# A change to a kernel

A Trainium2 kernel in raw Bass. Each change is traced through the code before it is run; then its result is given, and at the end why.

## The inputs

From the reference program:

~~~python
kernel_name = 'mk_xattn_ffn_d2_seqx_r4_8c0225'
~~~

The reference program's inputs, by name, type and shape:

~~~text
x: float32 [8, 256, 512]
ctx_512: float32 [8, 256, 128]
L0_xattn_Wq: float32 [512, 512]
L0_xattn_Wkv_expand: float32 [1024, 128]
L0_xattn_Wout: float32 [512, 512]
L0_ffn_W1: float32 [2048, 512]
L0_ffn_W2: float32 [512, 2048]
L1_xattn_Wq: float32 [2048, 512]
L1_xattn_w_kc_q: float32 [16, 128, 384]
L1_xattn_w_kc_kv: float32 [16, 128, 128]
L1_xattn_W_qr: float32 [16, 384, 64]
L1_xattn_W_kr: float32 [16, 128, 64]
L1_xattn_Wo: float32 [512, 2048]
L1_ffn_router_w: float32 [8, 512]
L1_ffn_down_w: float32 [8, 16, 512]
L1_ffn_up_w: float32 [8, 512, 16]
~~~

## The kernel

This version passes the check below. Parts that the changes do not touch are left out, as marked.

~~~python
from contextlib import ExitStack
import concourse.bass as bass
from concourse import mybir
F32 = mybir.dt.float32
F32R = mybir.dt.float32r
BF16 = mybir.dt.bfloat16
U32 = mybir.dt.uint32
ALU = mybir.AluOpType
ACT = mybir.ActivationFunctionType
AX = mybir.AxisListType
P = 128
B, S, D = 8, 256, 512
TPB = S // P
TILES = B * TPB
DC = D // P
CTX = 128
DMA = 16
EPS = 1e-5
H0, HD0 = 16, 32
GROUPS = H0 // 4
F = 2048
FC = F // P
# ... lines 23 to 25 left out
E, EI = 8, 16
G = E * EI
def products(pe, out, pairs, start=True, stop=True):
    last = None
# ... lines 30 to 32 left out
        last = pe.matmul(out, lh, rh, start=False, stop=stop and n == len(pairs) - 1)
    return last
def f32(ap):
    return ap.bitcast(F32)
# ... lines 37 to 44 left out
    def sb(self, name, shape, dt=F32):
        return self.stack.enter_context(self.nc.sbuf_tensor(f"{self.phase}_{name}", shape, dt))
    def ps(self, name, shape, dt=F32):
        return self.stack.enter_context(self.nc.psum_tensor(f"{self.phase}_{name}", shape, dt))
    def sem(self, name):
        return self.stack.enter_context(self.nc.semaphore(f"{self.phase}_{name}"))
    def block(self):
        return self.nc.Block()
class Store:
# ... lines 54 to 56 left out
        memory.sb("store", [P, units * self.UNIT // 4])
    def place(self, name, start, shape, dt=F32):
        return self.nc.alloc_sbuf_tensor_at(name, shape, dt, offset=self.offset + start * self.UNIT)[:]
def tile_stats(dve, x_tile, stats, mean_var):
    dve.bn_stats(stats, x_tile)
    dve.drain()
    return dve.bn_aggr(mean_var, stats)
def inverse_deviations(nc, phase, mv, rstd, loads=(), scale=1.0):
    with Memory(nc, phase) as m:
        var = m.sb("var", [P, TILES])
        dev = m.sb("dev", [P, TILES])
        sq = m.sb("sq", [P, TILES])
        var_ready, dev_ready = m.sem("var_ready"), m.sem("dev_ready")
        with m.block() as block:
            @block.sync
            def _(sp):
                for dst, src, arrived in loads:
                    sp.dma_start(dst, src).then_inc(arrived, DMA)
            @block.vector
            def _(dve):
                dve.tensor_scalar(var[:, :], mv[:, :, 1], EPS, None, ALU.add).then_inc(var_ready, 1)
                dve.wait_ge(dev_ready, 1)
                dve.reciprocal(rstd[:, :], dev[:, :])
                dve.drain()
                dve.tensor_tensor(sq[:, :], rstd[:, :], rstd[:, :], ALU.mult)
                dve.drain()
                dve.tensor_tensor(sq[:, :], sq[:, :], var[:, :], ALU.mult)
                dve.drain()
                dve.tensor_scalar(sq[:, :], sq[:, :], -0.5 * scale, 1.5 * scale, ALU.mult, ALU.add)
                dve.drain()
                dve.tensor_tensor(rstd[:, :], rstd[:, :], sq[:, :], ALU.mult)
            @block.scalar
            def _(act):
                act.wait_ge(var_ready, 1)
                act.activation(dev[:, :], var[:, :], ACT.Sqrt).then_inc(dev_ready, 1)
STEPS0 = [["S0", "lnt0+", "pv2'", "T3'", "proj0"],
# ... lines 93 to 112 stand in the diff
                    yield part, own, i
def layer0_attention(nc, io, X, mv, rstd, ident, identb, store, w1_raw, w1_in):
    SCALE = float(HD0) ** -0.5
    with Memory(nc, "a") as m:
        wq_h, wq_l, wo_h, wo_l = (store.place(name, at, [P, DC, D], F32R)
# ... lines 118 to 173 stand in the diff
        V = [store.place(f"V0_{i}", at, [P, TPB, D]) for i, at in enumerate((27, 18))]
        neg_max, sums, inv = (m.sb(n, [P, 2, 2, 2]) for n in ("neg_max", "sums", "inv"))
        probs = [m.sb(f"probs{i}", [P, 4, 3 * P]) for i in range(2)]
        pT = m.sb("pT", [P, 4, 3 * P])
        c_h, c_l = m.sb("c_h", [P, 4, S], F32R), m.sb("c_l", [P, 4, S], F32R)
        stats = m.sb("stats", [P, TPB, 6])
        s = m.ps("s", [P, 4, D])
        work = [m.ps(f"work{i}", [P, D]) for i in range(BANKS0)]
        ctx_in, ctx_hi, ctx_lo = m.sem("ctx_in"), m.sem("ctx_hi"), m.sem("ctx_lo")
        y_ready, y_turned, y_hi, y_lo = (m.sem(n) for n in ("y_ready", "y_turned", "y_hi", "y_lo"))
# ... lines 184 to 189 left out
        steps = [step for step in steps_of_layer0()]
        pieces = [step for step in steps if step[0] != "S"]
        bank_of = {piece: n % BANKS0 for n, piece in enumerate(pieces)}
        held_by = {piece: pieces[n - BANKS0] for n, piece in enumerate(pieces) if n >= BANKS0}
# ... lines 194 to 203 stand in the diff
                    if piece in held_by:
                        kind, b, i = held_by[piece]
                        slot = b * 4 + i
                        if kind == "lnt":
                            pe.wait_ge(y_lo, b * TPB + i + 1)
                        elif kind == "proj":
                            pe.wait_ge(proj_lo, slot + 1)
                        elif kind == "v":
                            pe.wait_ge(v_moved, b * TPB + i + 1)
                        elif kind == "pv":
                            pe.wait_ge(c_lo, slot + 1)
                        elif kind == "out":
                            pe.wait_ge(added, b * TPB + i + 1)
                        elif kind == "TX":
                            pe.wait_ge(k1_copied, slot + 1)
                        else:
                            pe.wait_ge(k0_copied, 2 * slot + (1 if kind == "TY" else 2))
                    return work[bank_of[piece]]
# ... lines 222 to 227 stand in the diff
                        out, tok, keys = slice(t * P, t * P + width), slice(t * P, (t + 1) * P), slice(0, width)
                        for n, (q, k) in enumerate(((qk_l, qk_h), (qk_h, qk_l), (qk_h, qk_h))):
                            for h in range(4):
                                rows = slice(32 * h, 32 * h + 32)
                                pe.matmul(s[:, h, out], q[rows, 0, i, tok], k[rows, 1, i, keys], start=t == 0 and n == 0,
                                          stop=False, tile_position=(32 * h, 0))
                    for h in range(4):
                        pe.matmul(s[:, h, 0:P], identb[:, :], maskb[:, :], start=False, stop=False)
# ... lines 236 to 242 stand in the diff
                def project(b, i, out):
                    h, l, ch, cl = yT_h[b % 2], yT_l[b % 2], cT_h[b % 2], cT_l[b % 2]
# ... lines 245 to 256 stand in the diff
                def turn_probs(kind, b, i, out):
                    slot = b * 4 + i
                    pe.wait_ge(normed, 2 * slot + (1 if kind == "TY" else 2))
                    if kind == "TX":
                        for h in range(4):
                            last = pe.transpose(out[:, h * P:(h + 1) * P], probs[i % 2][:, h, 2 * P:3 * P], ident[:, :])
# ... lines 263 to 269 left out
                def weigh_values(b, i, out):
                    slot = b * 4 + i
                    if i == 0:
                        pe.wait_ge(v_moved, (b + 1) * TPB)
                    pe.wait_ge(k0_copied, 2 * slot + 2)
# ... lines 275 to 278 left out
                    pe.wait_ge(k1_copied, slot + 1)
                    for h in range(4):
                        head, rows = slice((4 * i + h) * HD0, (4 * i + h + 1) * HD0), slice(32 * h, 32 * h + 32)
                        last = pe.matmul(out[rows, P:S], V[b % 2][:, 1, head], pT[:, h, S:S + P], start=False, stop=True,
                                         tile_position=(0, 32 * h))
                    last.then_inc(weighted, 1)
# ... lines 285 to 290 stand in the diff
                for kind, b, i in steps:
                    if kind == "S":
                        scores(b, i)
                        continue
                    out = take_bank((kind, b, i))
# ... lines 296 to 301 left out
                    elif kind == "pv":
                        weigh_values(b, i, out)
                    elif kind == "out":
                        project_out(b, i, out)
                    else:
# ... lines 307 to 313 stand in the diff
                    act.wait_ge(ctx_in, (b + 1) * DMA)
# ... lines 315 to 321 stand in the diff
                    act.wait_ge(y_turned, b * TPB + i + 1)
                    out = work[bank_of["lnt", b, i]]
                    act.activation(yT_h[b % 2][:, :, i * P:(i + 1) * P], out[:, :].rearrange("p (c t) -> p c t", c=DC),
                                   ACT.Copy).then_inc(y_hi, 1)
                def split_proj(b, i):
                    if not b < B:
                        return
                    act.wait_ge(projected, b * 4 + i + 1)
                    out = work[bank_of["proj", b, i]]
                    act.activation(qk_h[:, :, i, :], out[:, :].rearrange("p (a t) -> p a t", a=2), ACT.Copy).then_inc(proj_hi, 1)
                def exponentials(b, i, pair, q):
                    slot = b * 4 + i
                    if q == 0:
                        act.wait_ge(maxed, 2 * slot + pair + 1)
                        if pair == 0 and slot >= 2:
                            act.wait_ge(p_turned, 3 * (slot - 1))
# ... lines 338 to 343 left out
                def copy_probs(b, i):
                    if not 0 <= b:
                        return
                    for pair, kind in enumerate(("TY", "TZ")):
                        act.wait_ge(p_turned, 3 * (b * 4 + i) + pair + 1)
                        act.activation(pT[:, 2 * pair:2 * pair + 2, 0:S],
                                       work[bank_of[kind, b, i]][:, :].rearrange("p (h t) -> p h t", h=2), ACT.Copy
                                       ).then_inc(k0_copied, 1)
                def split_c(b, i):
                    if not 0 <= b:
# ... lines 354 to 367 stand in the diff
                        split_y(b + 2, 0)
                    exponentials(b, 0, 0, 0)
                    split_c(b - 1, 2)
                    exponentials(b, 0, 0, 1)
                    if b == 0:
                        split_proj(0, 2)
                    exponentials(b, 0, 1, 0)
                    exponentials(b, 0, 1, 1)
# ... lines 376 to 389 stand in the diff
                    exponentials(b, 2, 0, 1)
# ... lines 391 to 398 stand in the diff
                    exponentials(b, 3, 0, 1)
                    exponentials(b, 3, 1, 0)
                    exponentials(b, 3, 1, 1)
                    split_proj(b + 1, 3)
                copy_probs(B - 1, 2)
                split_c(B - 1, 2)
                copy_probs(B - 1, 3)
                split_c(B - 1, 3)
            @block.gpsimd
            def _(pool):
# ... lines 409 to 416 stand in the diff
                def normalise(b, i):
                    for pair in range(2):
                        pool.wait_ge(inverted, 2 * (b * 4 + i) + pair + 1)
                        for q in range(2):
                            p = probs[i % 2][:, 2 * pair:2 * pair + 2, q * P:(2 * q + 1) * P]
# ... lines 422 to 435 stand in the diff
                    normalise(b, 3)
            @block.vector
            def _(dve):
                def split_context(b):
# ... lines 440 to 446 stand in the diff
                    dve.wait_ge(y_hi, b * TPB + i + 1)
                    tok, out = slice(i * P, (i + 1) * P), work[bank_of["lnt", b, i]]
                    dve.tensor_tensor(yT_l[b % 2][:, :, tok], out[:, :].rearrange("p (c t) -> p c t", c=DC),
                                      f32(yT_h[b % 2][:, :, tok]), ALU.subtract).then_inc(y_lo, 1)
                def split_proj(b, i):
                    if not 0 <= b < B:
                        return
                    dve.wait_ge(proj_hi, b * 4 + i + 1)
                    out = work[bank_of["proj", b, i]]
                    dve.tensor_tensor(qk_l[:, :, i, :], out[:, :].rearrange("p (a t) -> p a t", a=2), f32(qk_h[:, :, i, :]),
                                      ALU.subtract).then_inc(proj_lo, 1)
# ... lines 458 to 464 left out
                def invert(b, i, pair):
                    if not 0 <= b:
                        return
                    slot = b * 4 + i
                    dve.wait_ge(exped, 2 * slot + pair + 1)
                    if slot > 0:
                        dve.wait_ge(normed, 2 * slot + pair - 1)
                    dve.reciprocal(inv[:, pair, :, :], sums[:, pair, :, :]).then_inc(inverted, 1)
                def copy_probs(b, i):
                    if not 0 <= b:
                        return
                    slot = b * 4 + i
                    dve.wait_ge(p_turned, 3 * slot + 3)
# ... lines 478 to 490 left out
                def add_output(b, i):
# ... lines 492 to 495 left out
                    dve.tensor_tensor(xt, xt, work[bank_of["out", b, i]][:, :], ALU.add).then_inc(added, 1)
                def new_stats(b):
                    if not 0 <= b:
                        return
                    dve.drain()
                    for i in range(TPB):
                        dve.bn_stats(stats[:, i, :], X[:, b * TPB + i, :])
# ... lines 503 to 516 stand in the diff
                    if b > 0:
                        split_proj(b, 3)
                    maxima(b, 0, 0)
                    maxima(b, 0, 1)
# ... lines 521 to 523 left out
                        copy_probs(b - 1, 3)
                    else:
                        split_proj(0, 2)
                    invert(b, 0, 0)
# ... lines 528 to 546 stand in the diff
                    invert(b, 2, 0)
                    add_output(b - 1, 1)
# ... lines 549 to 558 stand in the diff
                    invert(b, 3, 0)
                invert(B - 1, 3, 1)
                copy_probs(B - 1, 2)
                split_c(B - 1, 2)
# ... lines 563 to 567 left out
CH = 4
def quantise_weights(nc, w1_raw, w2_raw, w1, w2, mean, w1_in, w2_in):
    with Memory(nc, "bw") as w:
        raw, dst = ([a.rearrange("p c n -> p (c n)").rearrange("p (c n) -> p c n", c=CH) for a in pair]
                    for pair in ((w1_raw, w2_raw), (w1, w2)))
        part, total = w.sb("part", [P, 2, CH]), w.sb("total", [P, 2])
        ones, scale = w.sb("ones", [P, P]), w.sb("scale", [P, 2])
# ... lines 575 to 577 left out
        with w.block() as block:
            @block.gpsimd
            def _(pool):
                pool.memset(ones[:, :], 1.0).then_inc(ones_ready, 1)
            def arrived(eng, i):
                if i == 0:
                    eng.wait_ge(w1_in, DMA)
                else:
                    eng.wait_ge(w2_in, CH * DMA)
            @block.tensor
            def _(pe):
                pe.wait_ge(ones_ready, 1)
                for i in range(2):
                    pe.wait_ge(summed, i + 1)
                    pe.matmul(all_sums[:, i:i + 1], ones[:, :], total[:, i:i + 1], start=True, stop=True).then_inc(crossed, 1)
            @block.vector
            def _(dve):
                def sums(i):
# ... lines 596 to 598 left out
                    dve.drain()
                    dve.wait_ge(act_summed, i + 1)
                    dve.tensor_reduce(total[:, i:i + 1], part[:, i, :], AX.X, ALU.add).then_inc(summed, 1)
                    dve.wait_ge(crossed, i + 1)
                    dve.tensor_scalar(mean[:, i:i + 1], all_sums[:, i:i + 1], 1.0 / (F * D), 1e-5, ALU.mult, ALU.max)
                    dve.drain()
                    dve.reciprocal(scale[:, i:i + 1], mean[:, i:i + 1])
                    dve.drain()
                for i in range(2):
                    sums(i)
                    for c in range(CH):
                        dve.tensor_scalar(raw[i][:, c, :], raw[i][:, c, :], scale[:, i:i + 1], 1.0, ALU.mult, ALU.min)
                        dve.drain()
                        dve.tensor_scalar(raw[i][:, c, :], raw[i][:, c, :], -1.0, MAGIC, ALU.max, ALU.add).then_inc(rounded, 1)
# ... lines 613 to 622 left out
def layer0_feed_forward(nc, io, X, mv, rstd, identb, store, w1_raw, w1_in, ahead, ahead_in):
    with Memory(nc, "b") as m:
        w2_raw = store.place("w2_raw", 8, [P, FC, D])
        w1, w2 = store.place("w1", 18, [P, DC, F], BF16), store.place("w2", 22, [P, FC, D], BF16)
# ... lines 627 to 640 left out
        stats, new_mv = m.sb("stats", [P, 6]), m.sb("new_mv", [P, 2])
# ... lines 642 to 663 left out
        with m.block() as block:
            @block.sync
            def _(sp):
                wq, kcq, wqr, kckv = ahead
                sp.dma_start(kcq, io["kcq"].rearrange("h (c p) k -> p h c k", p=P)).then_inc(ahead_in, DMA)
                sp.dma_start(wqr, io["wqr"].rearrange("h (c p) r -> p h c r", p=P)).then_inc(ahead_in, DMA)
                sp.dma_start(wq, io["wq1"].rearrange("(h k) d -> k h d", k=P)).then_inc(ahead_in, DMA)
                sp.dma_start(kckv, io["kckv"].rearrange("h k d -> k h d")).then_inc(ahead_in, DMA)
# ... lines 672 to 707 left out
            def _(act):
                def step(t, par, at):
# ... lines 710 to 725 left out
                    if has(at, 3):
                        act.wait_ge(x_turned, t + 4)
                        act.activation(xqT[:], xT[:], ACT.Copy).then_inc(x_copied, 1)
                all_steps(act, step)
            @block.vector
            def _(dve):
                def scales(i):
                    dve.drain()
                    dve.tensor_scalar(unit[:, i:i + 1], amax[:, i:i + 1], 1e-5, 1.0 / 127.0, ALU.max, ALU.mult)
                    dve.drain()
# ... lines 736 to 746 left out
                def quantise_tokens(t, par):
# ... lines 748 to 751 left out
                    dve.drain()
# ... lines 753 to 755 left out
                    dve.drain()
                    dve.tensor_scalar(yr[:, :], y[:, :], q_scale[:, 0:1], MAGIC, ALU.mult, ALU.add)
                    dve.drain()
                    dve.tensor_scalar(xq[par][:, :], yr[:, :], -MAGIC, 127.0, ALU.add, ALU.min).then_inc(x_quant, 1)
                def quantise_hidden(t):
                    dve.wait_ge(h_rounded, t + 1)
                    after(dve, h_turned, 2 * t)
                    dve.tensor_scalar(hq[:, :], hr[:, :], -MAGIC, 127.0, ALU.add, ALU.min).then_inc(h_quant, 1)
                def new_stats(t):
                    xt = X[:, bass.ds(t, 1), :].rearrange("p a d -> p (a d)")
                    tile_stats(dve, xt, stats[:, :], new_mv[:, :])
                    dve.drain()
                    dve.tensor_copy(mv[:, bass.ds(t, 1), :].rearrange("p a d -> p (a d)"), new_mv[:, :])
                def step(t, par, at):
# ... lines 770 to 777 left out
                    else:
                        dve.drain()
# ... lines 780 to 783 left out
                dve.drain()
                new_stats(TILES - 1)
def score_weights(nc, A_h, A_l, ahead, ahead_in, ident, loads):
    with Memory(nc, "cw") as w:
        wq, kcq, wqr, _ = ahead
# ... lines 789 to 797 left out
        with w.block() as block:
            @block.sync
            def _(sp):
                for dst, src, arrived in loads[0]:
                    sp.dma_start(dst, src).then_inc(arrived, DMA)
                sp.wait_ge(midT_made, 2)
                for dst, src, arrived in loads[1]:
                    sp.dma_start(dst, src).then_inc(arrived, DMA)
            @block.tensor
            def _(pe):
                pe.wait_ge(ahead_in, 4 * DMA)
# ... lines 809 to 839 left out
            def _(act):
                for g in range(2):
                    act.wait_ge(midT_made, g + 1)
                    act.activation(midT[:, g * PB:(g + 1) * PB, :], banks[g][:, :].rearrange("p (h r) -> p h r", h=PB),
                                   ACT.Copy).then_inc(midT_moved, 1)
# ... lines 845 to 856 left out
            def _(dve):
                for n in range(2 * DC):
                    cols = slice(n // DC * D, (n // DC + 1) * D)
                    dve.wait_ge(A_hi, n + 1)
                    dve.tensor_tensor(A_l[:, n % DC, cols], turned[2 + n % 2][:, :], f32(A_h[:, n % DC, cols]),
                                      ALU.subtract).then_inc(A_lo, 1)
def value_weights(nc, io, kr_h, kr_l, VO_h, VO_l, kckv, wo, wo_in, rope_first):
    with Memory(nc, "cv") as w:
        kr = w.sb("kr", [P, H1 * R1])
        banks = [w.ps(f"bank{i}", [P, D]) for i in range(4)]
        kr_in, made, split_hi, split_lo, kr_hi = (
# ... lines 868 to 870 left out
            def _(sp):
                sp.dma_start(kr[:], io["kr"]).then_inc(kr_in, DMA)
            @block.gpsimd
            def _(pool):
                rope_first(pool)
            @block.tensor
            def _(pe):
                pe.wait_ge(wo_in, DMA)
                for h in range(H1):
                    if h >= 4:
                        pe.wait_ge(split_lo, h - 3)
                    pe.matmul(banks[h % 4][:, :], kckv[:, h, :], wo[:, h, :], start=True, stop=True).then_inc(made, 1)
            @block.scalar
            def _(act):
                act.wait_ge(kr_in, DMA)
                act.activation(kr_h[:, :], kr[:, :], ACT.Copy).then_inc(kr_hi, 1)
                for h in range(H1):
                    act.wait_ge(made, h + 1)
                    act.activation(VO_h[:, h, :], banks[h % 4][:, :], ACT.Copy).then_inc(split_hi, 1)
            @block.vector
            def _(dve):
                dve.wait_ge(kr_hi, 1)
                dve.tensor_tensor(kr_l[:, :], kr[:, :], f32(kr_h[:, :]), ALU.subtract)
                for h in range(H1):
                    dve.wait_ge(split_hi, h + 1)
                    dve.tensor_tensor(VO_l[:, h, :], banks[h % 4][:, :], f32(VO_h[:, h, :]), ALU.subtract
                                      ).then_inc(split_lo, 1)
def layer1_attention(nc, io, X, mv, rstd, ident, store, ahead, ahead_in, expert_raw, expert_in):
    with Memory(nc, "c") as m:
        A_h, A_l = (store.place(name, at, [P, DC, H1 * R1], F32R) for name, at in (("A_h", 18), ("A_l", 22)))
        VO_h, VO_l = (store.place(name, at, [P, H1, D], F32R) for name, at in (("VO_h", 0), ("VO_l", 8)))
        wo, wo_in = store.place("wo1", 8, [P, H1, D]), m.sem("wo_in")
        kr_h, kr_l = m.sb("kr_h", [P, H1 * R1], F32R), m.sb("kr_l", [P, H1 * R1], F32R)
        table = m.sb("table", [P, 4, S])
        ctx_raw = m.sb("ctx_raw", [P, 4, S])
# ... lines 906 to 908 left out
        table_in, ctx_in, kv_ready = m.sem("table_in"), m.sem("ctx_in"), m.sem("kv_ready")
# ... lines 910 to 930 left out
        own = (slice(0, R1), slice(R1, P))
# ... lines 932 to 935 left out
        stats, new_mv = m.sb("stats", [P, TPB, 6]), m.sb("new_mv", [P, TPB, 2])
# ... lines 937 to 940 left out
        y_ready = m.sem("y_ready")
# ... lines 942 to 951 left out
        def b_no(b, slot, what, last=False):
# ... lines 953 to 965 left out
        with m.block() as block:
            @block.sync
            def _(sp):
                for dst, name in zip(expert_raw, ("wd", "wu", "iota")):
                    src = io[name].rearrange("(c p) n -> p c n", p=P) if name == "wd" else io[name]
                    sp.dma_start(dst[:], src).then_inc(expert_in, DMA)
                with sp.Fori(1, B) as b:
                    sp.wait_ge(kv_ready, b)
                    sp.dma_start(ctx_raw[:], io["ctx1"][bass.ds(b, 1), :, :, :].rearrange("b p a s -> p (b a) s")
                                 ).then_inc(ctx_in, DMA)
# ... lines 976 to 986 left out
            def _(pe):
# ... lines 988 to 1040 left out
                def slots(b, par, is_first, is_last):
# ... lines 1042 to 1077 left out
            def _(act):
                def split_y(t, n):
                    bank, made, hi = ((bank_a, a_made, a_hi), (bank_b, b_made, b_hi))[t]
                    act.wait_ge(made, n + 1)
                    act.activation(yT_h[:, :, t * P:(t + 1) * P], bank[:, :].rearrange("p (c t) -> p c t", c=DC), ACT.Copy
                                   ).then_inc(hi, 1)
                def split_proj(n):
                    act.wait_ge(a_made, n + 1)
                    act.activation(qk_h[:, :], bank_a[:, :], ACT.Copy).then_inc(a_hi, 1)
                def split_context(n):
                    act.wait_ge(b_made, n + 1)
                    act.activation(c_h[:, :], bank_b[:, :], ACT.Copy).then_inc(b_hi, 1)
# ... lines 1090 to 1093 left out
                def exponentials(s, p, h):
# ... lines 1095 to 1103 left out
                def slots(b, par, is_first, is_last):
# ... lines 1105 to 1126 left out
            def _(dve):
                def normalise_y(b):
                    for t in range(TPB):
                        tile = b * TPB + t
                        dve.tensor_scalar(y[:, t, :], X[:, bass.ds(tile, 1), :].rearrange("p a d -> p (a d)"),
                                          mv[:, bass.ds(tile, 1), 0:1].rearrange("p a d -> p (a d)"),
                                          rstd[:, bass.ds(tile, 1)], ALU.subtract, ALU.mult).then_inc(y_ready, 1)
                def split_y(t, n):
                    bank, hi, free = ((bank_a, a_hi, a_free), (bank_b, b_hi, b_free))[t]
                    dve.wait_ge(hi, n + 1)
                    cols = slice(t * P, (t + 1) * P)
                    dve.tensor_tensor(yT_l[:, :, cols], bank[:, :].rearrange("p (c t) -> p c t", c=DC), f32(yT_h[:, :, cols]),
                                      ALU.subtract).then_inc(free, 1)
                def split_proj(n):
                    dve.wait_ge(a_hi, n + 1)
                    dve.tensor_tensor(qk_l[:, :], bank_a[:, :], f32(qk_h[:, :]), ALU.subtract).then_inc(a_free, 1)
                def split_context(n):
                    dve.wait_ge(b_hi, n + 1)
                    dve.tensor_tensor(c_l[:, :], bank_b[:, :], f32(c_h[:, :]), ALU.subtract).then_inc(b_free, 1)
# ... lines 1146 to 1154 left out
                def normalise(s, p):
                    dve.wait_ge(exped, s + 1)
                    dve.reciprocal(inv[:, :], sums[:, :])
                    dve.drain()
                    for i in range(4):
                        last = dve.tensor_scalar(probs[p % 2][:, i, :], probs[p % 2][:, i, :], inv[:, i:i + 1], None, ALU.mult)
                    last.then_inc(normed, 1)
# ... lines 1162 to 1171 left out
                def slots(b, par, is_first, is_last):
# ... lines 1173 to 1204 left out
def layer1_experts(nc, out_dram, X, mv, rstd, ident, expert_raw, expert_in):
    GE, WIDTH = G + E, 256
    with Memory(nc, "d") as m:
# ... lines 1208 to 1215 left out
        index_f, mask, gate = m.sb("index_f", [P, TPB, 8]), m.sb("mask", [P, TPB, E]), m.sb("gate", [P, TPB, E])
# ... lines 1217 to 1222 left out
        y_ready, turned, y_hi, y_lo = m.sem("y_ready"), m.sem("turned"), m.sem("y_hi"), m.sem("y_lo")
# ... lines 1224 to 1240 left out
        with m.block() as block:
            @block.sync
            def _(sp):
                dst = out_dram.rearrange("(t p) d -> p t d", p=P)
                with sp.Fori(0, B) as b:
                    sp.wait_ge(added, b * TPB + TPB)
                    sp.dma_start(dst[:, bass.ds(b * TPB, TPB), :], X[:, bass.ds(b * TPB, TPB), :]).then_inc(stored, DMA)
                sp.wait_ge(stored, B * DMA)
# ... lines 1249 to 1302 left out
            def _(dve):
                def normalise_y(b):
# ... lines 1305 to 1367 left out
def program(nc, io, out):
    with Memory(nc, "g") as g:
        X = g.sb("x", [P, TILES, D])
        mv = g.sb("mean_var", [P, TILES, 2])
        rstd = g.sb("rstd", [P, TILES])
        ident = g.sb("ident", [P, P])
        identb = g.sb("identb", [P, P], BF16)
        store = Store(nc, g, 28)
        w1_raw = store.place("w1_raw", 0, [P, DC, F])
        ahead = (store.place("wq1", 0, [P, H1, D]), store.place("kcq", 8, [P, H1, 3, P]),
                 store.place("wqr", 14, [P, H1, 3, R1]), store.place("kckv", 26, [P, H1, CTX]))
        w1_in, ahead_in = g.sem("w1_in"), g.sem("ahead_in")
# ... lines 1380 to 1422 left out
def kernel(**inputs):
# ... lines 1424 to 1428 left out
    io = {n: nc.dram_tensor(f"in_{n}", a.shape, mybir.dt.from_np(a.dtype), kind="ExternalInput").ap()
# ... lines 1430 to 1434 left out
~~~

## The check

Each version is built for the chip and then run in the instruction-level simulator with its race detector on. The run must end, and the outputs must be finite and agree with the reference within bounds. A version can fail by a data race, a semaphore race, a deadlock, NaN or inf, wrong values, a read of memory that it has not written, or a refusal by the build. The simulator fills memory that was never written with NaN and refuses most reads of bytes that still belong to an earlier tile.

## Change 1, to the kernel above

~~~diff
--- before.py
+++ after.py
@@ -93,20 +93,22 @@
           ["S1", "pv3'", "proj1", "out0'", "T0"],
           ["S2", "v0", "out1'", "pv0", "proj2", "T1"],
           ["S3", "lnt1+", "v1", "pv1", "proj3", "T2"]]
-BEGIN0 = ["lnt0", "lnt1", "proj0", "proj1", "lnt0+", "lnt1+"]
-FIRST0 = ["S0", "proj2'", "proj3'", "lnt0+", "v0'", "v1'", "proj0"]
+BEGIN0 = ["lnt0", "lnt1", "proj0", "proj1"]
+FIRST0 = [["S0", "proj2'", "proj3'", "lnt0~", "lnt1~", "v0'", "v1'"],
+          ["S1", "proj0", "proj1", "T0"],
+          ["S2", "v0", "pv0", "proj2", "T1"],
+          ["S3", "lnt0+", "lnt1+", "v1", "pv1", "proj3", "T2"]]
 END0 = ["pv2'", "T3'", "pv3'", "out0'", "out1'"]
 BANKS0 = 4
 def steps_of_layer0():
     for x in BEGIN0:
-        kind, i = x.rstrip("'+0123"), int(x.strip("'+")[-1])
-        yield kind, int("+" in x), i
+        yield x.rstrip("0123"), 0, int(x[-1])
     for b in range(B + 1):
-        slots = [END0] if b == B else [FIRST0] + STEPS0[1:] if b == 0 else STEPS0
+        slots = [END0] if b == B else FIRST0 if b == 0 else STEPS0
         for slot in slots:
             for x in slot:
-                kind, i = x.rstrip("'+0123"), int(x.strip("'+")[-1])
-                own = b + (1 if kind in ("proj", "v") else 0) + (2 if "+" in x else 0) - (1 if "'" in x else 0)
+                kind, i = x.rstrip("'~+0123"), int(x.strip("'~+")[-1])
+                own = b + (1 if kind in ("proj", "v") or "~" in x else 0) + (2 if "+" in x else 0) - (1 if "'" in x else 0)
                 if not 0 <= own < B:
                     continue
                 for part in (("TY", "TZ", "TX") if kind == "T" else (kind,)):
@@ -118,56 +120,22 @@
                                   for name, at in (("wq0_h", 8), ("wq0_l", 10), ("wo0_h", 14), ("wo0_l", 16)))
         wkv_h, wkv_l = store.place("wkv0_h", 12, [P, 2 * D], F32R), store.place("wkv0_l", 13, [P, 2 * D], F32R)
         maskb = m.sb("maskb", [P, P], BF16)
-        with Memory(nc, "aw") as w:
-            raw = w.sb("raw", [P, 5 * 1024])
-            identf, maskf = ident, w.sb("maskf", [P, P])
-            stats = w.sb("stats", [P, TILES, 6])
-            raws = [raw[:, 0:2048].rearrange("p (c n) -> p c n", c=DC), raw[:, 2048:3072],
-                    raw[:, 3072:5120].rearrange("p (c n) -> p c n", c=DC)]
-            x_in, w_in, c_in = [w.sem(f"x_in{g}") for g in range(TILES // 4)], [w.sem(f"w_in{i}") for i in range(3)], w.sem("c_in")
-            split_hi = w.sem("split_hi")
-            XG = 4
-            with w.block() as block:
-                @block.sync
-                def _(sp):
-                    sp.dma_start(raws[0], io["wq0"].rearrange("(c p) n -> p c n", p=P)).then_inc(w_in[0], DMA)
-                    sp.dma_start(raws[1], io["wkv0"]).then_inc(w_in[1], DMA)
-                    sp.dma_start(raws[2], io["wo0"].rearrange("(c p) n -> p c n", p=P)).then_inc(w_in[2], DMA)
-                    sp.dma_start(identf[:, :], io["ident"]).then_inc(c_in, DMA)
-                    sp.dma_start(maskf[:, :], io["mask"]).then_inc(c_in, DMA)
-                @block.gpsimd
-                def _(pool):
-                    pool.wait_ge(c_in, 2 * DMA)
-                    pool.tensor_copy(identb[:, :], identf[:, :])
-                    pool.tensor_copy(maskb[:, :], maskf[:, :])
-                @block.scalar
-                def _(act):
-                    for g in range(TILES // XG):
-                        act.dma_start(X[:, XG * g:XG * g + XG, :],
-                                      io["x"].rearrange("(t p) d -> p t d", p=P)[:, XG * g:XG * g + XG, :]
-                                      ).then_inc(x_in[g], DMA)
-                    for i, hi in enumerate((wq_h, wkv_h, wo_h)):
-                        act.wait_ge(w_in[i], DMA)
-                        act.activation(hi[:], raws[i], ACT.Copy).then_inc(split_hi, 1)
-                @block.vector
-                def _(dve):
-                    los = ((wq_h, wq_l), (wkv_h, wkv_l), (wo_h, wo_l))
-                    for g in range(TILES // XG):
-                        dve.wait_ge(x_in[g], DMA)
-                        for t in range(XG * g, XG * g + XG):
-                            dve.bn_stats(stats[:, t, :], X[:, t, :])
-                        if g < len(los):
-                            hi, lo = los[g]
-                            dve.wait_ge(split_hi, g + 1)
-                            dve.tensor_tensor(lo[:], raws[g], f32(hi[:]), ALU.subtract)
-                    dve.drain()
-                    for t in range(TILES):
-                        dve.bn_aggr(mv[:, t, :], stats[:, t, :])
-        inverse_deviations(nc, "as", mv, rstd, scale=SCALE)
+        wq_raw, wo_raw = (store.place(name, at, [P, DC, D]) for name, at in (("wq0_raw", 0), ("wo0_raw", 3)))
+        wkv_raw, maskf = store.place("wkv0_raw", 2, [P, 2 * D]), store.place("mask_raw", 5, [P, P])
+        var, dev, sq = m.sb("var", [P, TILES]), m.sb("dev", [P, TILES]), m.sb("sq", [P, TILES])
+        first_stats = m.sb("first_stats", [P, TILES, 6])
+        loads = [(0, 1), (1, 2)] + [(TPB * b, TPB * b + TPB) for b in range(1, B)]
+        groups = [(0, TPB), (TPB, 2 * TPB), (2 * TPB, TILES)]
+        x_in, wq_in = [m.sem(f"x_in{i}") for i in range(len(loads))], [m.sem(f"wq_in{c}") for c in range(DC)]
+        wkv_in, wo_in = [m.sem(f"wkv_in{i}") for i in range(2)], m.sem("wo_in")
+        ident_in, mask_in, masked = m.sem("ident_in"), m.sem("mask_in"), m.sem("masked")
+        wq_hi, wq_lo, wkv_hi, k_lo, v_lo, wo_hi, wo_lo = (
+            m.sem(n) for n in ("wq_hi", "wq_lo", "wkv_hi", "k_lo", "v_lo", "wo_hi", "wo_lo"))
+        var_ready, dev_ready, rstd_ready, y0_ready = (m.sem(n) for n in ("var_ready", "dev_ready", "rstd_ready", "y0_ready"))
         y = store.place("y0", 26, [P, TPB, D])
         yT_h = m.sb("yT_h0", [P, DC, S], F32R)[:], store.place("a_yT_h1", 19, [P, DC, S], F32R)
         yT_l = m.sb("yT_l0", [P, DC, S], F32R)[:], store.place("a_yT_l1", 20, [P, DC, S], F32R)
-        ctx_raw = m.sb("ctx_raw", [P, S])
+        ctx_raw = [m.sb(f"ctx_raw{i}", [P, S]) for i in range(2)]
         cT_h = [m.sb(f"cT_h{i}", [P, S], F32R) for i in range(2)]
         cT_l = [m.sb(f"cT_l{i}", [P, S], F32R) for i in range(2)]
         qk_h, qk_l = m.sb("qk_h", [P, 2, GROUPS, S], F32R), m.sb("qk_l", [P, 2, GROUPS, S], F32R)
@@ -194,10 +162,43 @@
         with m.block() as block:
             @block.sync
             def _(sp):
-                for b in range(B):
-                    if b > 0:
-                        sp.wait_ge(ctx_lo, b)
-                    sp.dma_start(ctx_raw[:, :], io["ctxT"][:, b * S:(b + 1) * S]).then_inc(ctx_in, DMA)
+                x_tiles = io["x"].rearrange("(t p) d -> p t d", p=P)
+                wq, wo = (io[name].rearrange("(c p) n -> p c n", p=P) for name in ("wq0", "wo0"))
+                def load_x(i):
+                    tiles = slice(*loads[i])
+                    sp.dma_start(X[:, tiles, :], x_tiles[:, tiles, :]).then_inc(x_in[i], DMA)
+                def load_context(b):
+                    if b >= 2:
+                        sp.wait_ge(ctx_lo, b - 1)
+                    sp.dma_start(ctx_raw[b % 2][:, :], io["ctxT"][:, b * S:(b + 1) * S]).then_inc(ctx_in, DMA)
+                load_x(0)
+                load_x(1)
+                sp.dma_start(ident[:, :], io["ident"]).then_inc(ident_in, DMA)
+                for c in range(DC):
+                    sp.dma_start(wq_raw[:, c, :], wq[:, c, :]).then_inc(wq_in[c], DMA)
+                load_context(0)
+                for i in range(2):
+                    half = slice(i * D, (i + 1) * D)
+                    sp.dma_start(wkv_raw[:, half], io["wkv0"][:, half]).then_inc(wkv_in[i], DMA)
+                sp.dma_start(maskf, io["mask"]).then_inc(mask_in, DMA)
+                load_x(2)
+                sp.wait_ge(ctx_in, DMA)
+                load_context(1)
+                for i in range(3, len(loads)):
+                    load_x(i)
+                sp.dma_start(wo_raw, wo).then_inc(wo_in, DMA)
+                sp.wait_ge(ctx_in, 2 * DMA)
+                load_context(2)
+                sp.wait_ge(ctx_in, 3 * DMA)
+                load_context(3)
+                sp.wait_ge(wq_lo, DC)
+                sp.wait_ge(k_lo, 1)
+                sp.wait_ge(v_lo, 1)
+                sp.wait_ge(masked, 1)
+                sp.wait_ge(wo_lo, DC)
+                sp.dma_start(w1_raw, io["w1"].rearrange("(c p) n -> p c n", p=P)).then_inc(w1_in, DMA)
+                for b in range(4, B):
+                    load_context(b)
             @block.tensor
             def _(pe):
                 def take_bank(piece):
@@ -222,6 +223,8 @@
                 def scores(b, i):
                     slot = b * 4 + i
                     pe.wait_ge(proj_lo, slot + 1)
+                    if slot == 0:
+                        pe.wait_ge(masked, 1)
                     if slot > 0:
                         pe.wait_ge(exped, 2 * slot)
                     for t, width in enumerate((P, S)):
@@ -236,7 +239,11 @@
                         last = pe.matmul(s[:, h, 2 * P:3 * P], identb[:, :], maskb[:, :], start=False, stop=True)
                     last.then_inc(scored, 1)
                 def turn_y(b, i, out):
-                    pe.wait_ge(y_ready, b * TPB + i + 1)
+                    if b == 0:
+                        pe.wait_ge(ident_in, DMA)
+                        pe.wait_ge(y0_ready, 1)
+                    else:
+                        pe.wait_ge(y_ready, (b - 1) * TPB + i + 1)
                     for c in range(DC):
                         last = pe.transpose(out[:, c * P:(c + 1) * P], y[:, i, c * P:(c + 1) * P], ident[:, :])
                     last.then_inc(y_turned, 1)
@@ -245,12 +252,17 @@
                     if i == 0:
                         pe.wait_ge(y_lo, (b + 1) * TPB)
                         pe.wait_ge(ctx_lo, b + 1)
+                    if b == 0 and i == 0:
+                        pe.wait_ge(wq_lo, DC)
+                        pe.wait_ge(k_lo, 1)
                     cols = slice(i * P, (i + 1) * P)
                     products(pe, out[:, 0:S], [(wq_h[:, c, cols], wq_l[:, c, cols], h[:, c, :], l[:, c, :])
                                                for c in range(DC)])
                     products(pe, out[:, S:2 * S], [(wkv_h[:, cols], wkv_l[:, cols], ch[:, :], cl[:, :])]).then_inc(projected, 1)
                 def values(b, i, out):
                     pe.wait_ge(ctx_lo, b + 1)
+                    if b == 0 and i == 0:
+                        pe.wait_ge(v_lo, 1)
                     tok = slice(i * P, (i + 1) * P)
                     products(pe, out[:, :], [(cT_h[b % 2][:, tok], cT_l[b % 2][:, tok], wkv_h[:, D:2 * D], wkv_l[:, D:2 * D])]
                              ).then_inc(valued, 1)
@@ -285,6 +297,8 @@
                 def project_out(b, i, out):
                     if i == 0:
                         pe.wait_ge(c_lo, (b + 1) * 4)
+                        if b == 0:
+                            pe.wait_ge(wo_lo, DC)
                     tok = slice(i * P, (i + 1) * P)
                     products(pe, out[:, :], [(c_h[:, j, tok], c_l[:, j, tok], wo_h[:, j, :], wo_l[:, j, :])
                                              for j in range(4)]).then_inc(put_out, 1)
@@ -307,7 +321,13 @@
                         turn_probs(kind, b, i, out)
             @block.scalar
             def _(act):
-                act.dma_start(w1_raw, io["w1"].rearrange("(c p) n -> p c n", p=P)).then_inc(w1_in, DMA)
+                def deviations(g):
+                    tiles = slice(*groups[g])
+                    act.wait_ge(var_ready, g + 1)
+                    act.activation(dev[:, tiles], var[:, tiles], ACT.Sqrt).then_inc(dev_ready, 1)
+                def split_wo(c):
+                    act.wait_ge(wo_in, DMA)
+                    act.activation(wo_h[:, c, :], wo_raw[:, c, :], ACT.Copy).then_inc(wo_hi, 1)
                 def split_context(b):
                     if not b < B:
                         return
@@ -315,7 +335,7 @@
                     if b >= 2:
                         act.wait_ge(projected, (b - 1) * 4)
                         act.wait_ge(valued, (b - 1) * TPB)
-                    act.activation(cT_h[b % 2][:, :], ctx_raw[:, :], ACT.Copy).then_inc(ctx_hi, 1)
+                    act.activation(cT_h[b % 2][:, :], ctx_raw[b % 2][:, :], ACT.Copy).then_inc(ctx_hi, 1)
                 def split_y(b, i):
                     if not b < B:
                         return
@@ -354,14 +374,20 @@
                         return
                     act.wait_ge(weighted, b * 4 + i + 1)
                     act.activation(c_h[:, i, :], work[bank_of["pv", b, i]][:, 0:S], ACT.Copy).then_inc(c_hi, 1)
-                split_context(0)
+                deviations(0)
+                for c in range(DC):
+                    act.wait_ge(wq_in[c], DMA)
+                    act.activation(wq_h[:, c, :], wq_raw[:, c, :], ACT.Copy).then_inc(wq_hi, 1)
                 split_y(0, 0)
                 split_y(0, 1)
-                split_context(1)
+                split_context(0)
+                for i in range(2):
+                    half = slice(i * D, (i + 1) * D)
+                    act.wait_ge(wkv_in[i], DMA)
+                    act.activation(wkv_h[:, half], wkv_raw[:, half], ACT.Copy).then_inc(wkv_hi, 1)
                 split_proj(0, 0)
                 split_proj(0, 1)
-                split_y(1, 0)
-                split_y(1, 1)
+                deviations(1)
                 for b in range(B):
                     copy_probs(b - 1, 2)
                     if b > 0:
@@ -376,14 +402,22 @@
                     copy_probs(b - 1, 3)
                     if b == 0:
                         split_proj(0, 3)
-                        split_y(b + 2, 0)
-                    split_proj(b + 1, 0)
+                        split_context(1)
+                        split_y(1, 0)
+                        split_y(1, 1)
+                    else:
+                        split_proj(b + 1, 0)
                     split_c(b - 1, 3)
                     exponentials(b, 1, 0, 0)
+                    if b == 0:
+                        split_proj(1, 0)
+                    exponentials(b, 1, 0, 1)
                     split_proj(b + 1, 1)
-                    exponentials(b, 1, 0, 1)
                     exponentials(b, 1, 1, 0)
                     exponentials(b, 1, 1, 1)
+                    if b == 0:
+                        split_wo(0)
+                        split_wo(1)
                     copy_probs(b, 0)
                     split_context(b + 2)
                     exponentials(b, 2, 0, 0)
@@ -391,8 +425,14 @@
                     exponentials(b, 2, 1, 0)
                     exponentials(b, 2, 1, 1)
                     split_c(b, 0)
+                    if b == 0:
+                        split_wo(2)
+                        split_wo(3)
+                        deviations(2)
                     split_proj(b + 1, 2)
                     copy_probs(b, 1)
+                    if b == 0:
+                        split_y(2, 0)
                     split_y(b + 2, 1)
                     exponentials(b, 3, 0, 0)
                     split_c(b, 1)
@@ -409,8 +449,7 @@
                 def normalise_y(b, i):
                     if not b < B:
                         return
-                    if b >= 1:
-                        pool.wait_ge(y_turned, (b - 1) * TPB + i + 1)
+                    pool.wait_ge(y_turned, (b - 1) * TPB + i + 1)
                     tile = b * TPB + i
                     pool.tensor_scalar(y[:, i, :], X[:, tile, :], mv[:, tile, 0:1], rstd[:, tile:tile + 1],
                                        ALU.subtract, ALU.mult).then_inc(y_ready, 1)
@@ -422,14 +461,38 @@
                             last = pool.tensor_tensor(p, p, inv[:, pair, q, :].unsqueeze(2).broadcast_to([P, 2, (q + 1) * P]),
                                                       ALU.mult)
                         last.then_inc(normed, 1)
-                for b in range(2):
-                    normalise_y(b, 0)
-                    normalise_y(b, 1)
-                normalise_y(2, 0)
-                normalise_y(2, 1)
+                def split_wo(c):
+                    pool.wait_ge(wo_hi, c + 1)
+                    pool.tensor_tensor(wo_l[:, c, :], wo_raw[:, c, :], f32(wo_h[:, c, :]), ALU.subtract).then_inc(wo_lo, 1)
+                for c in range(DC):
+                    pool.wait_ge(wq_hi, c + 1)
+                    pool.tensor_tensor(wq_l[:, c, :], wq_raw[:, c, :], f32(wq_h[:, c, :]), ALU.subtract).then_inc(wq_lo, 1)
+                pool.wait_ge(ident_in, DMA)
+                pool.tensor_copy(identb[:, :], ident[:, :])
+                pool.wait_ge(mask_in, DMA)
+                pool.tensor_copy(maskb[:, :], maskf)
+                pool.drain().then_inc(masked, 1)
+                pool.wait_ge(wkv_hi, 2)
+                pool.tensor_tensor(wkv_l[:, D:2 * D], wkv_raw[:, D:2 * D], f32(wkv_h[:, D:2 * D]), ALU.subtract).then_inc(v_lo, 1)
+                pool.wait_ge(rstd_ready, 2)
+                normalise_y(1, 0)
+                normalise_y(1, 1)
                 for b in range(B):
                     normalise(b, 0)
                     normalise(b, 1)
+                    if b == 0:
+                        split_wo(0)
+                        split_wo(1)
+                        normalise(0, 2)
+                        split_wo(2)
+                        split_wo(3)
+                        pool.wait_ge(rstd_ready, 3)
+                        normalise_y(2, 0)
+                        normalise_y(2, 1)
+                        normalise(0, 3)
+                        normalise_y(3, 0)
+                        normalise_y(3, 1)
+                        continue
                     normalise_y(b + 3, 0)
                     normalise(b, 2)
                     normalise_y(b + 3, 1)
@@ -440,7 +503,7 @@
                     if not b < B:
                         return
                     dve.wait_ge(ctx_hi, b + 1)
-                    dve.tensor_tensor(cT_l[b % 2][:, :], ctx_raw[:, :], f32(cT_h[b % 2][:, :]), ALU.subtract).then_inc(ctx_lo, 1)
+                    dve.tensor_tensor(cT_l[b % 2][:, :], ctx_raw[b % 2][:, :], f32(cT_h[b % 2][:, :]), ALU.subtract).then_inc(ctx_lo, 1)
                 def split_y(b, i):
                     if not b < B:
                         return
@@ -503,14 +566,43 @@
                     dve.drain()
                     for i in range(TPB):
                         dve.bn_aggr(mv[:, b * TPB + i, :], stats[:, i, :])
-                split_context(0)
+                def first_statistics(i):
+                    dve.wait_ge(x_in[i], DMA)
+                    for tile in range(*loads[i]):
+                        dve.bn_stats(first_stats[:, tile, :], X[:, tile, :])
+                def deviations(g):
+                    tiles = slice(*groups[g])
+                    dve.drain()
+                    for tile in range(*groups[g]):
+                        dve.bn_aggr(mv[:, tile, :], first_stats[:, tile, :])
+                    dve.drain()
+                    dve.tensor_scalar(var[:, tiles], mv[:, tiles, 1], EPS, None, ALU.add).then_inc(var_ready, 1)
+                    dve.wait_ge(dev_ready, g + 1)
+                    dve.reciprocal(rstd[:, tiles], dev[:, tiles])
+                    dve.drain()
+                    dve.tensor_tensor(sq[:, tiles], rstd[:, tiles], rstd[:, tiles], ALU.mult)
+                    dve.drain()
+                    dve.tensor_tensor(sq[:, tiles], sq[:, tiles], var[:, tiles], ALU.mult)
+                    dve.drain()
+                    dve.tensor_scalar(sq[:, tiles], sq[:, tiles], -0.5 * SCALE, 1.5 * SCALE, ALU.mult, ALU.add)
+                    dve.drain()
+                    dve.tensor_tensor(rstd[:, tiles], rstd[:, tiles], sq[:, tiles], ALU.mult)
+                    dve.drain().then_inc(rstd_ready, 1)
+                first_statistics(0)
+                first_statistics(1)
+                deviations(0)
+                for i in range(TPB):
+                    last = dve.tensor_scalar(y[:, i, :], X[:, i, :], mv[:, i, 0:1], rstd[:, i:i + 1], ALU.subtract, ALU.mult)
+                last.then_inc(y0_ready, 1)
                 split_y(0, 0)
                 split_y(0, 1)
-                split_context(1)
+                split_context(0)
+                dve.wait_ge(wkv_hi, 1)
+                dve.tensor_tensor(wkv_l[:, 0:D], wkv_raw[:, 0:D], f32(wkv_h[:, 0:D]), ALU.subtract).then_inc(k_lo, 1)
+                first_statistics(2)
                 split_proj(0, 0)
                 split_proj(0, 1)
-                split_y(1, 0)
-                split_y(1, 1)
+                deviations(1)
                 for b in range(B):
                     invert(b - 1, 3, 1)
                     copy_probs(b - 1, 2)
@@ -528,19 +620,28 @@
                     invert(b, 0, 1)
                     if b == 0:
                         split_proj(0, 3)
-                        split_y(b + 2, 0)
+                        split_context(1)
+                        split_y(1, 0)
+                        split_y(1, 1)
                         move_values(0, 0)
                         move_values(0, 1)
-                    split_proj(b + 1, 0)
+                        first_statistics(3)
+                    else:
+                        split_proj(b + 1, 0)
                     maxima(b, 1, 0)
                     split_c(b - 1, 3)
                     maxima(b, 1, 1)
+                    if b == 0:
+                        split_proj(1, 0)
                     split_proj(b + 1, 1)
                     invert(b, 1, 0)
                     add_output(b - 1, 0)
                     invert(b, 1, 1)
                     copy_probs(b, 0)
                     split_context(b + 2)
+                    if b == 0:
+                        first_statistics(4)
+                        first_statistics(5)
                     maxima(b, 2, 0)
                     move_values(b + 1, 0)
                     maxima(b, 2, 1)
@@ -549,10 +650,16 @@
                     new_stats(b - 1)
                     invert(b, 2, 1)
                     split_c(b, 0)
+                    if b == 0:
+                        for i in range(6, len(loads)):
+                            first_statistics(i)
+                        deviations(2)
                     split_proj(b + 1, 2)
                     copy_probs(b, 1)
                     maxima(b, 3, 0)
                     maxima(b, 3, 1)
+                    if b == 0:
+                        split_y(2, 0)
                     split_y(b + 2, 1)
                     move_values(b + 1, 1)
                     split_c(b, 1)
~~~

### Trace

1. Hunks in order.
- Step lists: `BEGIN0` is shortened, `FIRST0` becomes four slots and `~` marks batch b+1.
- Setup: blocks "aw" and `inverse_deviations` go. Raw weights move to store units 0 to 5, with new stats buffers, semaphores, and two `ctx_raw`.
- - SP: loads X, ident, weights, mask, contexts (`ctx_in`) and `w1_raw`.
- PE: waits on `masked`, `ident_in`, `y0_ready`, `wq_lo`, `k_lo`, `v_lo`, `wo_lo`.
- ACT: `deviations`, weight high parts, reordered batch 0.
- Pool: `wq_l`, V half of `wkv_l`, `wo_l`, identb and maskb, y from batch 1 on.
- DVE: first statistics, deviations, y of batch 0, K half of `wkv_l`, reordered batch 0.

2. Space in the store. `w1_raw` holds 4*2048*4 = 32 KiB at 0, with `w2_raw` at 8, so a unit is 4 KiB. `wq_raw` takes units 0-1, `wkv_raw` 2, `wo_raw` 3-4, mask 5. The split weights begin at 8. No overlap within this block, except with `w1_raw` itself. Does its DMA overwrite live raw data? SP waits `wq_lo` 4, `k_lo` 1, `v_lo` 1, `masked` 1 and `wo_lo` 4 first. Each low part follows its high part, so all readers have finished.

3. PE pieces by hand. lnt00, lnt01, proj00, proj01 | proj02, proj03, lnt10, lnt11 | v00, v01, proj10, proj11 | TY00, TZ00, TX00, v10 | pv00, proj12, TY01, TZ01 | TX01, lnt20, lnt21, v11 | pv01, proj13, TY02, TZ02 | TX02, then lnt30. The parser strips `~` in both places and gives `lnt0~` batch 1. Every reuse waits for its holder: lnt20 waits for proj12 (`proj_lo` 7), TY02 for lnt21 (`y_lo` 6), TY00 for v00 (`v_moved` 1).

4. Does `split_y(2, 0)` overwrite `yT_h[0]` while proj03 reads it? It waits `y_turned` 5, made by lnt20, which PE executes after proj03. The Trainium skill's tensor page says matmuls start and complete in program order. The same order covers `qk_h`: proj10 follows S0, proj11 follows S1, proj12 S2 and proj13 S3.

5. Statistics. `loads` has 9 entries: (0,1), (1,2), (2,4) to (14,16). Groups are 0-1, 2-3 and 4-15. Before `deviations(1)`, statistics 2 is taken; before `deviations(2)`, 3, 4, 5 and 6 to 8. Drains separate `bn_stats`, `bn_aggr` and the arithmetic, and `dve.drain().then_inc(rstd_ready, 1)` publishes. Pool waits 2 for batch 1 and 3 for batches 2 and 3. All covered.

6. The y counters. Batch 0 uses `y0_ready`; batch 1 waits `y_ready` 1 and 2 on PE. Pool's overwrite for batch 1 waits `y_turned` 1 and 2. The shift by one batch is consistent.

7. Can batch 0 lock up? Pool runs normalise 0 and 1, then `split_wo(0)`, needing ACT after its slot 1 exponentials; their own waits ask for scores and maxima, and slots below 2 carry no `p_turned` wait. `normalise(0, 2)` follows ACT's and DVE's slot 2. `split_wo(2)` needs ACT past `split_c(0, 0)`, hence pv00, hence v10 and `ctx_lo` 2. DVE does `split_context(1)` in slot 0, and ACT does it there too. `deviations(2)` stands before `split_proj(1, 2)` on both ACT and DVE. No cycle appears on the printed lines.

8. New operands. The pool operations touch SBUF only. PE's `identb` and `maskb` reads follow `masked`, incremented on a drain. Its reads of `wq_l`, the two `wkv_l` halves and `wo_l` follow waits at the first project, values and project_out. These all hold.

9. Context data. `load_context(b)` reuses `ctx_raw[b % 2]`, waiting `ctx_lo` b-1, the finished subtraction of batch b-2. Buffer overwrites are therefore ordered.

10. Is the count in `ctx_in` ordered as well? Load 1 follows `sp.wait_ge(ctx_in, DMA)`, load 2 follows `2 * DMA`, and load 3 follows `3 * DMA`. Those three are serial. Next comes `for b in range(4, B): load_context(b)`. Load 4 waits only `ctx_lo` 3, besides the weight waits. `ctx_lo` 3 comes from DVE's `split_context(2)`, which rests on `ctx_in` 48. Load 3 raises the semaphore from 48 to 64, and nothing so far demands 64.

11. Does a weight wait close it indirectly? `wo_lo` 4 comes from Pool after ACT's `split_wo(3)` in b = 0. ACT's wait for 64 sits in `split_context(3)`, called in b = 1. `wq_lo`, `k_lo`, `v_lo` and `masked` are earlier still. None of them implies that load 3 has landed.

12. Loads 3 and 4 can thus be in flight together, both incrementing `ctx_in`. ACT's `act.wait_ge(ctx_in, (b + 1) * DMA)` for batch 3 needs 64, and can be met by a mix of both DMAs' increments. The Trainium skill's DMA page warns of exactly this: two DMAs in flight sharing a semaphore let the wait pass before the first has fully landed, and a common issuing queue does not give completion order.

13. The trips after repeat it. Load 5 waits `ctx_lo` 4, which proves 64 but not load 4's 80; load 7 waits `ctx_lo` 6, which proves 96 but not load 6's 112. The removed form waited `ctx_lo` b before load b, so load b-1 had been consumed and only one was ever in flight. Doubling the buffer took that protection away, and only the first loads got a replacement.

14. Other shared counters: X, `wq_in` and `wkv_in` have one semaphore per transfer; `wo_in`, `ident_in` and `mask_in` carry one transfer each. None has this weakness.

15. Weighing: arithmetic, banks, space and progress appear sound. The one fault is the unordered increments on `ctx_in` from load 4 on. Timing would probably land load 3 long before, so values may be right, yet the race detector judges order. The expected first failure is a semaphore race at `ctx_in`; any data race on `ctx_raw` would follow from the same wait.

Verdict before the run: it fails with a semaphore race (chance of passing: 14 in 100).

### Result

The version failed with a semaphore race.

~~~text
SemaphoreRace: Activation (I-3225) waits for semaphore $133 a_ctx_in >= 64, which can be met by SP (I-98) (incremented it to 64) and also by SP (I-106) (incremented it to 80): on hardware the wait may pass after either.
~~~

## Trying a fix

Steps 10 to 13 already found this fault. SP's I-98 is load 3, bringing `a_ctx_in` to 64; I-106 is load 4, bringing it to 80. Activation's wait I-3225 is `split_context(3)`. Loads 4 to 7 each need the preceding load's full count first.

~~~diff
--- before.py
+++ after.py
@@ -199,4 +199,5 @@
                 sp.dma_start(w1_raw, io["w1"].rearrange("(c p) n -> p c n", p=P)).then_inc(w1_in, DMA)
                 for b in range(4, B):
+                    sp.wait_ge(ctx_in, b * DMA)
                     load_context(b)
             @block.tensor
~~~

Load b now follows `ctx_in` at `b * DMA`, so its increments come after all those that ACT's wait for batch b-1 counted. Loads 1 to 3 already had this order, and the `ctx_lo` wait still guards the buffer. The added wait rests only on DMAs issued earlier, so it closes no cycle. The remaining risk is a fault in the large reordering that this race hid; the printed order of the other semaphores looks sound. Chance of passing: 88 in 100.

The patched version passed the check.

The run confirms that, in the simulator, waiting for `b * DMA` removes the race and that no second failure stood behind it; the patched version was not run on a chip. It cures the fault at loads 4 to 7 with one line. It gives up having loads b-1 and b of `ctx_raw` in flight together, which one semaphore per buffer would keep. No other printed place needs mending.

## Why change 1 failed

A load's increments that a wait on `ctx_in` does not count must come after that wait or after all the increments that it counts; load 4's came after neither for ACT's wait for 64. The message names the two increments that can meet that wait. The Trainium skill's DMA page warns of two DMAs in flight on one semaphore and reports stale partitions from it on trn2. A chip could therefore read stale `ctx_raw`; this version on a chip is not run. Before the change, waiting `ctx_lo` b before load b proved load b-1 consumed.

The trace in hindsight. The verdict before the run was right, and for the real cause. Steps 10 and 11 decided it, and both hold: neither the reuse wait nor a weight wait stands in for the missing one. Step 13's 80 and 112 recount correctly. Step 15's view that load 3 would probably land in time is a guess about timing. The passing patched version settles for the simulator the doubts of steps 2 to 8 on store overlap, bank reuse, counters and progress. The trace named no second fault of its own, only a possible data race on `ctx_raw` from the same wait.

To carry over. When a change doubles a DMA's buffer and relaxes the reuse wait by one, check separately the semaphore that the loads share. Where each load's count is waited for singly, issue a load only after the previous load's full count is proven, or give each buffer its own semaphore. Loads that only one wait for their total counts need no order among themselves. Do this for the steady loop as well as the first loads.
